# A change to a kernel

A Trainium2 kernel in raw Bass. Each change is traced through the code before it is run; then its result is given, and at the end why.

## The inputs

From the reference program:

~~~python
kernel_name = 'mk_pixart_resid_d1_seqx_r4_2f8f26'
~~~

The reference program's inputs, by name, type and shape:

~~~text
x: float32 [2, 1024, 256]
ctx_1024: float32 [2, 154, 256]
condB_tau: float32 [2]
fside_BxS2_0: float32 [2, 154]
L0_xcond_Wq: float32 [256, 256]
L0_xcond_bq: float32 [256]
L0_xcond_Wk: float32 [256, 256]
L0_xcond_bk: float32 [256]
L0_xcond_Wv: float32 [256, 256]
L0_xcond_bv: float32 [256]
L0_xcond_Wo: float32 [256, 256]
L0_xcond_bo: float32 [256]
L0_ffn_router_w: float32 [256, 8]
L0_ffn_router_b: float32 [8]
L0_ffn_w1: float32 [8, 256, 2048]
L0_ffn_b1: float32 [8, 2048]
L0_ffn_w2: float32 [8, 1024, 256]
L0_ffn_b2: float32 [8, 256]
~~~

## The kernel

This version passes the check below. Parts that the changes do not touch are left out, as marked.

~~~python
from contextlib import ExitStack
import numpy as np
import concourse.bass as bass
from concourse import mybir
ALU = mybir.AluOpType
ACT = mybir.ActivationFunctionType
AX_X = mybir.AxisListType.X
F32 = mybir.dt.float32
BF16 = mybir.dt.bfloat16
I32 = mybir.dt.int32
U32 = mybir.dt.uint32
P = 128
BATCH, SEQ, DIM = 2, 1024, 256
HEADS, HDIM = 16, 16
CTX = 154
CTX_PAD = 160
HEAD_ROWS = 128
REST = CTX - HEAD_ROWS
EXPERTS, HIDDEN = 8, 1024
EPS = 1e-5
SCALE = HDIM ** -0.5
TOKENS = BATCH * SEQ
TILES = TOKENS // P
CHUNK = 512
CHUNKS = TOKENS // CHUNK
TPC = CHUNK // P
KD = DIM // P
GROUPS = HEADS // 4
SLOT_TILES = TOKENS // P + EXPERTS - 1
QUARTERS = 4
HQ = HIDDEN // QUARTERS
KH = HQ // P
HIDDEN_BLOCKS = 2 * KH
BANK = 512
Q_PARTS = (0, 0, 1, 1, 0, 2)
K_PARTS = (0, 1, 0, 1, 2, 0)
SPLIT = len(Q_PARTS) * HDIM
STACK = SPLIT + 3
HEADS_PER_BANK = BANK // CTX
SCORE_BANKS = -(-HEADS // HEADS_PER_BANK)
UNITS_PER_GROUP = 5
UNITS = GROUPS * UNITS_PER_GROUP
EXPERT_W = KD * 2 * HQ + KH * DIM
EARLY_EXPERTS = 2
MAX_AT = 1
UNIT_AT = 3
OUT_PERIOD = 5
TURN_O, NORMALISE, TURN_ON, COPY_ON, PROJECT, RESIDUAL, NORM2, TURN_X2, COPY_X2, ROUTE, LOGITS = 0, 1, 2, 3, 3, 4, 5, 6, 7, 7, 8
Q_AT = {1: (-1, 0), 2: (0, 3), 3: (0, 14)}
PROBS = 6
GATHERS = 4
RING = 3
def constants():
    p = np.arange(P)
    parts = {
        "ident": np.eye(P),
        "upper": (p[:, None] < p[None, :]) * 1.0,
        "slot_in_tile": np.tile(p, (P, 1)),
        "first_expert": np.tile(EXPERTS - np.arange(EXPERTS), (P, 1)),
        "tile_starts": np.tile(np.arange(TILES) * P, (P, 1)),
        "slot_tile": np.tile(np.arange(SLOT_TILES), (P, 1)),
        "tile_of_token": np.tile(np.arange(TILES), (P, 1)),
        "row": p[:, None],
        "one8": np.ones((P, EXPERTS)),
        "spare_row": TOKENS + np.stack([np.tile(p[:, None], (1, SLOT_TILES)),
                                        P * np.arange(SLOT_TILES)[None, :] + p[:, None]], axis=1).reshape(P, -1),
        "carry": np.tile((np.arange(EXPERTS * TILES) % TILES > 0) * 1.0, (P, 1)),
        "minus_head": -1.0 * ((p[:, None] % HEADS == np.arange(HEADS)[None, :]) & (p[:, None] < 3 * HEADS)),
        "rest_rows": ((p[:, None] // 32 == np.arange(4)[None, :]) & (p[:, None] % 32 < REST)) * 1.0,
    }
    at, spans = 0, {}
    for name, a in parts.items():
        spans[name] = (at, at + a.shape[1])
        at += a.shape[1]
    return np.concatenate([np.asarray(a, np.float32) for a in parts.values()], axis=1), spans
CONSTANTS, SPANS = constants()
def build(nc, x, ctx_t, tau, delta, wq, bq, wk, bk, wv, bv, wo, bo, rw, rb, weights, b1, b2, const, ones, out,
          q_parts, k_parts, d_parts, rows):
    ctx = ExitStack()
    early = ExitStack()
    with ctx:
        def sb(name, shape, dt=F32, stack=ctx):
            return stack.enter_context(nc.sbuf_tensor(name, shape, dt))
        def bank(name):
            return ctx.enter_context(nc.psum_tensor(name, [P, BANK], F32))
        def sem(name):
            return ctx.enter_context(nc.semaphore(name))
        consts = sb("consts", [P, CONSTANTS.shape[1]])
        slot_row = sb("slot_row", [P, 2, SLOT_TILES], U32)
        tile_expert = sb("tile_expert", [1, SLOT_TILES], I32)
        def const_of(name):
            return consts[:, SPANS[name][0]:SPANS[name][1]]
        ident = const_of("ident")
        ident_b = sb("ident_b", [P, P], BF16)[:, :]
        b1_sb = sb("b1_sb", [P, QUARTERS * EXPERTS, HIDDEN_BLOCKS])
        sb("first_experts", [P, EARLY_EXPERTS * EXPERT_W], stack=early)
        q_stack = sb("q_stack", [P, 3, HEADS, CHUNK], BF16, early)
        xn = sb("xn", [P, 2, TPC, DIM], stack=early)
        xn_t = sb("xn_t", [P, KD, CHUNK], stack=early)
        q_split = sb("q_split", [P, KD, 3, CHUNK], BF16, early)
        q_rest = sb("q_rest", [P, KD, CHUNK], stack=early)
        k_stack = sb("k_stack", [P, BATCH, HEADS, CTX_PAD], BF16, early)
        minus_max_sel = sb("minus_max_sel", [P, HEADS, HEAD_ROWS], BF16, early)
        minus_max_rest = sb("minus_max_rest", [P, HEADS, 32], BF16, early)
        wq_sb = sb("wq_sb", [P, KD, DIM], stack=early)
        wk_sb = sb("wk_sb", [P, KD, DIM], stack=early)
        wv_sb = sb("wv_sb", [P, KD, DIM], stack=early)
        row_max = sb("row_max", [P, 2, TPC, HEADS], stack=early)
        max_rest = sb("max_rest", [P, TPC, HEADS], stack=early)
        max_split = sb("max_split", [P, TPC, 3, HEADS], BF16, early)
        max_t = sb("max_t", [P, 2, CHUNK], BF16, early)
        v_main = sb("v_main", [P, BATCH, HEADS, 32], stack=early)
        v_rest = sb("v_rest", [P, BATCH, GROUPS, 4, 32], stack=early)
        probs = sb("probs", [P, PROBS, CHUNK], stack=early)
        x_sb = sb("x_sb", [P, TILES, DIM], stack=early)
        attn_t = sb("attn_t", [P, 2, GROUPS, CHUNK], stack=early)
        inverse = sb("inverse", [P, TPC, HEADS], stack=early)
        attn = sb("attn", [P, TPC, DIM], stack=early)
        attn_nt = sb("attn_nt", [P, TPC, KD, P], stack=early)
# ... lines 120 to 127 left out
        bv_sb = sb("bv_sb", [P, DIM], stack=early)
        tau_sb = sb("tau_sb", [P, BATCH], stack=early)
        stats1 = sb("stats1", [P, TILES, 6], stack=early)
        mv1 = sb("mv1", [P, TILES, 2], stack=early)
# ... lines 132 to 141 left out
        setup = early.enter_context(ExitStack())
        v_tmp = sb("v_tmp", [P, BATCH, DIM], stack=setup)
        ctx_sb = sb("ctx_sb", [P, KD, BATCH, CTX_PAD], stack=setup)
        k_full = sb("k_full", [P, KD, BATCH, CTX_PAD], stack=setup)
        k_rest = sb("k_rest", [P, KD, BATCH * CTX_PAD], stack=setup)
# ... lines 147 to 184 left out
        banks = [bank(f"bank{n}") for n in range(8)]
        score_ps, st_ps, o_ps, work_ps = banks[0:2], banks[2:4], banks[4:6], banks[6:8]
        h_ps, y_ps, xin_ps = banks[0:3], banks[3:6], banks[6:8]
        s_consts = sem("s_consts")
# ... lines 189 to 197 left out
        d_stored = sem("d_stored")
        ones_loaded = sem("ones_loaded")
        k_loaded = sem("k_loaded")
        q_stored = sem("q_stored")
        q_loaded = [sem(f"q_loaded{c}") for c in range(CHUNKS)]
        rows_stored = [sem(f"rows_stored{n}") for n in range(TPC)]
        zeros_stored = sem("zeros_stored")
        gathered = [sem(f"gathered{n}") for n in range(GATHERS)]
        s_out = sem("s_out")
        pool_ready = sem("pool_ready")
        sel_ready = sem("sel_ready")
        dve_step = sem("dve_step")
        pool_step = sem("pool_step")
        k_ready = sem("k_ready")
        k_split_done = sem("k_split_done")
        d_split_done = sem("d_split_done")
        v_ready = sem("v_ready")
        v_done = sem("v_done")
        ln1_stats = sem("ln1_stats")
        ln1_done = sem("ln1_done")
# ... lines 218 to 227 left out
        on_copied = sem("on_copied")
        q_high = sem("q_high")
        q_rest_done = sem("q_rest_done")
        q_low = sem("q_low")
        score_ready = sem("score_ready")
        max_done = sem("max_done")
        max_parts = sem("max_parts")
        mt_ready = sem("mt_ready")
        mt_copied = sem("mt_copied")
        st_ready = sem("st_ready")
        probs_ready = sem("probs_ready")
        pv_done = sem("pv_done")
        proj_ready = sem("proj_ready")
        x2_done = sem("x2_done")
        ln2_stats = sem("ln2_stats")
        ln2_done = sem("ln2_done")
        x2t_ready = sem("x2t_ready")
        x2t_copied = sem("x2t_copied")
        logits_ready = sem("logits_ready")
# ... lines 247 to 262 left out
        block = ctx.enter_context(nc.Block())
        def stack_slot(c):
            return (c + 2) % 3
        def out_ps(t):
            n = t % TPC if t >= TILES - TPC else 0
            return (work_ps, score_ps, st_ps, o_ps)[n]
        def slot_used(sem_of, engine, n, j):
            if j < RING:
                back = j + SLOT_TILES - max(i for i in range(SLOT_TILES) if i % RING == j)
            else:
                back = RING
            if not isinstance(n, int) or n >= back:
                engine.wait_ge(sem_of, n - back + 1)
        def due(c, i, step):
            return [TPC * (c - 1) + n for n in range(TPC) if c >= 1 and i == OUT_PERIOD * n + step]
        def q_due(c, i, step):
            return [chunk for chunk, at in Q_AT.items() if (c, i) == (at[0], at[1] + step)]
        STEPS = SCORE_BANKS * TPC
        @block.sync
        def _(sp):
            sp.dma_start(x_sb[:, 0:TPC, :], x[0:CHUNK, :].rearrange("(t p) d -> p t d", p=P)).then_inc(s_x[0], 16)
            sp.dma_start(consts[:, :], const).then_inc(s_consts, 16)
            for dst, src in ((ctx_sb[:, :, :, :].rearrange("p k b s -> p (k b) s"), ctx_t),
                             (wk_sb[:, :, :], wk.rearrange("(k p) n -> p k n", p=P)),
                             (bk_sb[:, :], bk),
                             (tau_sb[:, :], tau.rearrange("(o b) -> o b", o=1).to_broadcast([P, BATCH])),
                             (wv_sb[:, :, :], wv.rearrange("(k p) n -> p k n", p=P)),
                             (bv_sb[:, :], bv.rearrange("(o n) -> o n", o=1).to_broadcast([P, DIM]))):
                sp.dma_start(dst, src).then_inc(s_kv_inputs, 16)
            sp.dma_start(delta_sb[:, :], delta).then_inc(s_delta, 16)
            sp.dma_start(wq_sb[:, :, :], wq.rearrange("(k p) n -> p k n", p=P)).then_inc(s_q_weights, 16)
            sp.dma_start(bq_sb[:, :], bq).then_inc(s_q_weights, 16)
            for c in range(1, CHUNKS):
                sp.dma_start(x_sb[:, TPC * c:TPC * (c + 1), :],
                             x[CHUNK * c:CHUNK * (c + 1), :].rearrange("(t p) d -> p t d", p=P)).then_inc(s_x[c], 16)
            sp.dma_start(wo_sb[:, :, :], wo.rearrange("(k p) n -> p k n", p=P)).then_inc(s_out_weights, 16)
            sp.dma_start(bo_sb[:, :], bo.rearrange("(o n) -> o n", o=1).to_broadcast([P, DIM])).then_inc(s_out_weights, 16)
            sp.dma_start(rw_sb[:, :, :], rw.rearrange("(k p) n -> p k n", p=P)).then_inc(s_out_weights, 16)
            sp.dma_start(rb_sb[:, :], rb.rearrange("(o n) -> o n", o=1).to_broadcast([P, EXPERTS])).then_inc(s_out_weights, 16)
            sp.dma_start(b1_sb[:, :, :], b1.rearrange("p (e m) -> p e m", m=HIDDEN_BLOCKS)).then_inc(s_biases, 16)
            for n in range(3):
                sp.dma_start(q_stack[SPLIT:STACK, n, :, :].rearrange("p h s -> p (h s)"), ones).then_inc(ones_loaded, 16)
            sp.wait_ge(pool_ready, 1)
            sp.dma_start(rows[TOKENS:TOKENS + P, :], row_buf[:, 0, :]).then_inc(zeros_stored, 16)
            sp.wait_ge(d_split_done, 1)
            sp.dma_start(d_parts.rearrange("b w s -> b (w s)"),
                         delta_split[:, :, :].rearrange("b w s -> b (w s)")).then_inc(d_stored, 16)
            sp.wait_ge(k_split_done, 1)
            sp.dma_start(k_parts.rearrange("(m p) w s -> p m (w s)", p=P),
                         k_split[:, :, :, :].rearrange("p m w s -> p m (w s)")).then_inc(k_stored, 16)
            sp.wait_ge(d_stored, 16)
            sp.wait_ge(pool_ready, 3)
            for b in range(BATCH):
                src = d_parts[b].rearrange("w (o s) -> w o s", o=1).to_broadcast([3, HEADS, CTX])
                sp.dma_start(k_stack[SPLIT:STACK, b, :, 0:CTX], src).then_inc(k_loaded, 16)
            sp.wait_ge(k_stored, 16)
            for b in range(BATCH):
                for n, part in enumerate(K_PARTS):
                    src = k_parts[:, part, CTX_PAD * b:CTX_PAD * b + CTX].rearrange("(h d) s -> d h s", d=HDIM)
                    sp.dma_start(k_stack[HDIM * n:HDIM * (n + 1), b, :, 0:CTX], src).then_inc(k_loaded, 16)
            def regroup_q(c):
                sp.wait_ge(q_low, c + 1)
                sp.dma_start(q_parts[c].rearrange("(m p) w s -> p m (w s)", p=P),
                             q_split[:, :, :, :].rearrange("p m w s -> p m (w s)")).then_inc(q_stored, 16)
                sp.wait_ge(q_stored, 16 * (c + 1))
                if c >= 3:
                    sp.wait_ge(st_ready, UNITS * (c - 2))
                for n, part in enumerate(Q_PARTS):
                    src = q_parts[c][:, part, :].rearrange("(h d) s -> d h s", d=HDIM)
                    sp.dma_start(q_stack[HDIM * n:HDIM * (n + 1), stack_slot(c), :, :], src).then_inc(q_loaded[c], 16)
            def store_rows(t):
                sp.wait_ge(ln2_done, t + 1)
                sp.dma_start(rows[P * t:P * (t + 1), :], row_buf[:, t % TPC, :]).then_inc(rows_stored[t % TPC], 16)
            def load_experts(q, first, last):
                for e in range(first, last):
                    sp.dma_start(w_sb[:, (q % 2) * EXPERTS + e, :], weights[q, :, e, :]).then_inc(s_quarter[q], 16)
            regroup_q(0)
            for c in range(-1, CHUNKS):
# ... lines 341 to 345 left out
                if c == CHUNKS - 1:
                    sp.wait_ge(st_ready, UNITS * c)
                    load_experts(0, EARLY_EXPERTS, EXPERTS - 1)
                if c >= 1:
                    for t in range(TPC):
                        store_rows(TPC * (c - 1) + t)
            sp.wait_ge(st_ready, UNITS * CHUNKS)
            load_experts(0, EXPERTS - 1, EXPERTS)
            for t in range(TILES - TPC, TILES):
                store_rows(t)
            sp.wait_ge(pv_done, UNITS * CHUNKS)
            sp.dma_start(b2_sb[:, :, :].rearrange("p e n -> p (e n)"),
                         b2.rearrange("(o n) -> o n", o=1).to_broadcast([P, EXPERTS * DIM])).then_inc(s_biases, 16)
            for q in range(QUARTERS):
                if q == 1:
# ... lines 361 to 364 left out
                    sp.wait_ge(y_ready, SLOT_TILES * (q - 1))
                    load_experts(q, 0, EXPERTS)
                sp.wait_ge(s_quarter[q], 16 * EXPERTS)
                sp.sem_inc(quarter_ready, 1)
            sp.sem_inc(quarter_ready, 1)
        @block.gpsimd
        def _(pool):
            pool.memset(row_buf[:, 0, :], 0.0).then_inc(pool_ready, 1)
            pool.memset(minus_half[:, :], -0.5).then_inc(pool_ready, 1)
            pool.memset(k_stack[:, :, :, CTX:CTX_PAD], 0.0).then_inc(pool_ready, 1)
            pool.memset(v_main[:, :, :, :], 0.0).then_inc(pool_ready, 1)
            pool.memset(v_rest[:, :, :, :, :], 0.0).then_inc(pool_ready, 1)
            pool.memset(max_t[:, :, :], 0.0).then_inc(pool_ready, 1)
            def power(var, rstd, mv, t0, n, signal):
                pool.tensor_scalar(var[:, t0:t0 + n], mv[:, t0:t0 + n, 1], EPS, None, ALU.add).then_inc(pool_step, 1)
                count[0] += 1
                pool.wait_ge(pool_step, count[0])
                pool.tensor_tensor(rstd[:, t0:t0 + n], var[:, t0:t0 + n], minus_half[:, 0:n],
                                   ALU.pow).then_inc(signal, 1)
            count = [0]
            def power1(c):
                pool.wait_ge(ln1_stats, c + 1)
                if c == 0:
                    pool.wait_ge(pool_ready, 2)
                power(var1, rstd1, mv1, TPC * c, TPC, rstd1_done)
            def add_bo(c):
                pool.wait_ge(ln1_done, c + 1)
                if c == 0:
                    pool.wait_ge(s_out_weights, 64)
                at = x_sb[:, TPC * c:TPC * (c + 1), :]
                pool.tensor_tensor(at, at, bo_sb[:, :].rearrange("p (o n) -> p o n", o=1).to_broadcast([P, TPC, DIM]),
                                   ALU.add).then_inc(x_biased, 1)
            def power2(t):
                pool.wait_ge(ln2_stats, t + 1)
                power(var2, rstd2, mv2, t, 1, rstd2_done)
            power1(0)
# ... lines 401 to 413 left out
            for t in range(TILES - TPC, TILES):
                power2(t)
            pool.wait_ge(routed, 2)
            pool.wait_ge(zeros_stored, 16)
            for n in range(TPC):
                pool.wait_ge(rows_stored[n], 16 * CHUNKS)
            def gather(j):
                if j >= GATHERS:
                    pool.wait_ge(xin_ready, j - GATHERS + 1)
                    pool.wait_ge(y_started, j - GATHERS + 1)
                pool.indirect_dma_start(slot_in[:, j % GATHERS, :], None, rows,
                                        bass.IndirectOffsetOnAxis(slot_row[:, 0, j:j + 1], 0)).then_inc(gathered[j % GATHERS], 16)
            for j in range(GATHERS):
                gather(j)
            pool.wait_ge(s_biases, 32)
            for j in range(SLOT_TILES):
                expert = pool.value_load(tile_expert[0:1, j:j + 1], min_val=0, max_val=EXPERTS - 1)
                pool.wait_ge(gathered[j % GATHERS], 16 * (j // GATHERS + 1))
                pool.tensor_tensor(y_acc[:, j, :], slot_in[:, j % GATHERS, DIM:2 * DIM],
                                   b2_sb[:, bass.ds(expert, 1), :].rearrange("p o n -> p (o n)"),
# ... lines 434 to 436 left out
            for j in range(SLOT_TILES):
                pool.wait_ge(y_added, SLOT_TILES * (QUARTERS - 1) + j + 1)
                pool.indirect_dma_start(out, bass.IndirectOffsetOnAxis(slot_row[:, 1, j:j + 1], 0), y_acc[:, j, :],
                                        None).then_inc(s_out, 16)
            pool.wait_ge(s_out, 16 * SLOT_TILES)
        @block.tensor
        def _(pe):
            pe.wait_ge(s_consts, 16)
            pe.wait_ge(s_kv_inputs, 96)
            for m in range(KD):
                for k in range(KD):
                    ins = pe.matmul(score_ps[m][:, 0:BATCH * CTX_PAD], wk_sb[:, k, P * m:P * (m + 1)],
                                    ctx_sb[:, k, :, :].rearrange("p b s -> p (b s)"), start=(k == 0), stop=(k == KD - 1))
                ins.then_inc(k_ready, 1)
            for b in range(BATCH):
                for k in range(KD):
                    ins = pe.matmul(st_ps[b][:, 0:DIM], ctx_sb[:, k, b, 0:HEAD_ROWS], wv_sb[:, k, :],
                                    start=(k == 0), stop=(k == KD - 1))
                ins.then_inc(v_ready, 1)
                for j in range(4):
                    for k in range(KD):
                        ins = pe.matmul(o_ps[b][32 * j:32 * j + 32, 0:DIM], ctx_sb[:, k, b, HEAD_ROWS:CTX_PAD],
                                        wv_sb[:, k, :], start=(k == 0), stop=(k == KD - 1))
                ins.then_inc(v_ready, 1)
            def turn_x(c):
                pe.wait_ge(ln1_done, c + 1)
                if c >= 1:
                    pe.wait_ge(q_rest_done, KD * c)
                if c >= 2:
                    pe.wait_ge(mt_copied, 1)
                for k in range(KD):
                    for t in range(TPC):
                        ins = pe.transpose(work_ps[k][:, P * t:P * (t + 1)], xn[:, c % 2, t, P * k:P * (k + 1)], ident)
                    ins.then_inc(xt_ready, 1)
            def project_q(c):
                pe.wait_ge(xt_copied, KD * (c + 1))
                if c == 0:
                    pe.wait_ge(s_q_weights, 32)
                for m in range(KD):
                    for k in range(KD):
                        ins = pe.matmul(work_ps[m][:, :], wq_sb[:, k, P * m:P * (m + 1)], xn_t[:, k, :],
                                        start=(k == 0), stop=(k == KD - 1))
                    ins.then_inc(q_ready, 1)
            def scores(c, i):
                n = STEPS * c + i
                if n == 0:
                    pe.wait_ge(pool_ready, 6)
                    pe.wait_ge(ones_loaded, 48)
                    pe.wait_ge(k_loaded, 16 * BATCH * (len(K_PARTS) + 1))
                    pe.wait_ge(k_split_done, 1)
                if i == 0:
                    pe.wait_ge(q_loaded[c], 16 * len(Q_PARTS))
                if n >= 2:
                    pe.wait_ge(max_done, n - 1)
                t, first = i // SCORE_BANKS, HEADS_PER_BANK * (i % SCORE_BANKS)
                for h in range(first, min(first + HEADS_PER_BANK, HEADS)):
                    at = CTX * (h - first)
                    ins = pe.matmul(score_ps[n % 2][:, at:at + CTX], q_stack[0:STACK, stack_slot(c), h, P * t:P * (t + 1)],
                                    k_stack[0:STACK, c // 2, h, 0:CTX], start=True, stop=True)
                ins.then_inc(score_ready, 1)
            def turn_max(c):
                pe.wait_ge(max_parts, c + 1)
                if c >= 2:
                    pe.wait_ge(x2t_copied, TPC * (c - 1))
                pe.wait_ge(q_rest_done, KD * (CHUNKS if c >= 1 else 2))
                turned = work_ps[1][0:3 * HEADS, 0:CHUNK // 2].bitcast(BF16)
                for t in range(TPC):
                    ins = pe.transpose(turned[:, P * t:P * (t + 1)],
                                       max_split[:, t, :, :].rearrange("p w h -> p (w h)"), ident_b)
                ins.then_inc(mt_ready, 1)
            def scores_t(c, u):
                n = UNITS * c + u
                if n == 0:
                    pe.wait_ge(sel_ready, 2)
                    pe.wait_ge(v_done, 3 * BATCH + 2)
                if u == 0:
                    pe.wait_ge(mt_copied, c + 1)
                if n >= 2:
                    pe.wait_ge(probs_ready, n - 1)
                g, j = u // UNITS_PER_GROUP, u % UNITS_PER_GROUP - 1
                if j < 0:
                    for j in range(4):
                        h = 4 * g + j
                        o = st_ps[n % 2][32 * j:32 * j + 32, :]
                        pe.matmul(o, k_stack[0:STACK, c // 2, h, HEAD_ROWS:CTX_PAD], q_stack[0:STACK, stack_slot(c), h, :],
                                  start=True, stop=False)
                        ins = pe.matmul(o, minus_max_rest[:, h, :], max_t[:, c % 2, :], start=False, stop=True)
                else:
                    h = 4 * g + j
                    pe.matmul(st_ps[n % 2][:, :], k_stack[0:STACK, c // 2, h, 0:HEAD_ROWS],
                              q_stack[0:STACK, stack_slot(c), h, :], start=True, stop=False)
                    ins = pe.matmul(st_ps[n % 2][:, :], minus_max_sel[:, h, :], max_t[:, c % 2, :], start=False, stop=True)
                ins.then_inc(st_ready, 1)
            def values_rest(c, g):
                group = GROUPS * c + g
                pe.wait_ge(probs_ready, UNITS_PER_GROUP * group + 1)
                if group >= 2:
                    pe.wait_ge(o_copied, group - 1)
                pe.matmul(o_ps[group % 2][:, :], v_rest[:, c // 2, g, :, :].rearrange("p j n -> p (j n)"),
                          probs[:, UNITS_PER_GROUP * group % PROBS, :], start=True, stop=False,
                          skip_group_check=True).then_inc(pv_done, 1)
            def values(c, g):
                group = GROUPS * c + g
                n = UNITS_PER_GROUP * group + 1
                pe.wait_ge(probs_ready, n + 4)
                for j in range(4):
                    pe.matmul(o_ps[group % 2][32 * j:32 * j + 32, :], v_main[:, c // 2, 4 * g + j, :],
                              probs[:, (n + j) % PROBS, :], start=False, stop=True,
                              skip_group_check=True).then_inc(pv_done, 1)
            def turn_o(t):
                c = t // TPC
# ... lines 548 to 552 left out
                if c == CHUNKS - 1:
                    pe.wait_ge(max_done, STEPS * CHUNKS)
                    pe.wait_ge(probs_ready, UNITS * CHUNKS)
                pe.wait_ge(q_rest_done, KD * CHUNKS)
                for g in range(GROUPS):
# ... lines 558 to 560 left out
            def turn_on(t):
                pe.wait_ge(on_ready, t + 1)
                if 1 <= t <= TILES - TPC:
                    pe.wait_ge(x2t_copied, t)
                pe.wait_ge(mt_copied, min(t // TPC + 2, CHUNKS))
                for k in range(KD):
                    ins = pe.transpose(out_ps(t)[1][:, P * k:P * (k + 1)], attn[:, t % TPC, P * k:P * (k + 1)], ident)
                ins.then_inc(on_turned, 1)
            def project_out(t):
                pe.wait_ge(on_copied, t + 1)
                if t % TPC > 0 and t < TILES - TPC:
                    pe.wait_ge(logits_done, t)
                if t == 0:
                    pe.wait_ge(s_out_weights, 64)
                for k in range(KD):
                    ins = pe.matmul(out_ps(t)[0][:, 0:DIM], attn_nt[:, t % TPC, k, :], wo_sb[:, k, :],
                                    start=(k == 0), stop=(k == KD - 1))
                ins.then_inc(proj_ready, 1)
            def turn_x2(t):
                pe.wait_ge(ln2_done, t + 1)
                for k in range(KD):
                    ins = pe.transpose(out_ps(t)[1][:, P * k:P * (k + 1)], row_buf[:, t % TPC, P * k:P * (k + 1)], ident)
                ins.then_inc(x2t_ready, 1)
            def route(t):
                pe.wait_ge(x2t_copied, t + 1)
                if t % TPC < TPC - 1 and t < TILES - TPC:
                    pe.wait_ge(on_ready, t + 2)
                else:
                    pe.wait_ge(x2_done, t + 1)
                for k in range(KD):
                    ins = pe.matmul(out_ps(t)[0][:, 0:EXPERTS], x2n_t[:, t % TPC, k, :], rw_sb[:, k, :],
                                    start=(k == 0), stop=(k == KD - 1))
                ins.then_inc(logits_ready, 1)
# ... lines 594 to 621 left out
            hot = onehot_b[:, :, :].rearrange("p t e -> p (t e)")
            pe.matmul(score_ps[0][:, 0:TILES * EXPERTS], upper_b[:, :], hot, start=True, stop=True).then_inc(count_ready, 1)
            pe.matmul(score_ps[1][:, 0:TILES * EXPERTS], ones_b[:, :], hot, start=True, stop=True).then_inc(count_ready, 1)
            pe.wait_ge(hots_done, 1)
            for t in range(TILES):
# ... lines 627 to 630 left out
            def load_expert(j):
                experts[j] = pe.value_load(tile_expert[0:1, j:j + 1], min_val=0, max_val=EXPERTS - 1)
            def turn_in(j):
                pe.wait_ge(gathered[j % GATHERS], 16 * (j // GATHERS + 1))
                if j >= 2:
                    pe.wait_ge(xin_copied, j - 1)
                for k in range(KD):
                    ins = pe.transpose(xin_ps[j % 2][:, P * k:P * (k + 1)], slot_in[:, j % GATHERS, P * k:P * (k + 1)], ident)
                ins.then_inc(xin_ready, 1)
            def up(n, j):
                slot_used(biased, pe, n, j)
                pe.wait_ge(w1_moved, n + 1)
                for m in range(HIDDEN_BLOCKS):
                    for k in range(KD):
                        ins = pe.matmul(h_ps[j % RING][:, P * m:P * (m + 1)], w1_now[:, j % RING, k, P * m:P * (m + 1)],
                                        slot_xt[:, j, k, :], start=(k == 0), stop=(k == KD - 1))
                ins.then_inc(h_ready, 1)
            def down(n, j, buffer):
                slot_used(y_added, pe, n, j)
                pe.wait_ge(u_ready, n + 1)
                for k in range(KH):
                    at = KD * 2 * HQ + k * DIM
                    ins = pe.matmul(y_ps[j % RING][:, 0:DIM], act_ut[:, j % RING, k, :],
                                    w_sb[:, bass.ds(buffer + experts[j], 1), at:at + DIM].rearrange("p o n -> p (o n)"),
                                    start=(k == 0), stop=(k == KH - 1))
                ins.then_inc(y_ready, 1)
# ... lines 657 to 680 left out
        def _(act):
            def copy_xt(c):
                for k in range(KD):
                    act.wait_ge(xt_ready, KD * c + k + 1)
                    if c >= 1 and k == 0:
                        act.wait_ge(q_ready, KD * c)
                    act.activation(xn_t[:, k, :], work_ps[k][:, :], ACT.Copy).then_inc(xt_copied, 1)
            def q_highs(c):
                if c == 0:
                    act.wait_ge(s_q_weights, 32)
                for m in range(KD):
                    act.wait_ge(q_ready, KD * c + m + 1)
                    if c >= 1 and m == 0:
                        act.wait_ge(q_stored, 16 * c)
                    act.activation(q_split[:, m, 0, :], work_ps[m][:, :], ACT.Identity,
                                   bias=bq_sb[:, m:m + 1]).then_inc(q_high, 1)
            def copy_max(c):
                act.wait_ge(mt_ready, c + 1)
                if c == 0:
                    act.wait_ge(pool_ready, 6)
                if c >= 2:
                    act.wait_ge(st_ready, UNITS * (c - 1))
                act.activation(max_t[0:3 * HEADS, c % 2, :], work_ps[1][0:3 * HEADS, 0:CHUNK // 2].bitcast(BF16),
                               ACT.Copy).then_inc(mt_copied, 1)
            def exps(c, u):
                n = UNITS * c + u
                act.wait_ge(st_ready, n + 1)
                if n >= PROBS:
                    act.wait_ge(pv_done, n - PROBS + 1)
                act.activation(probs[:, n % PROBS, :], st_ps[n % 2][:, :], ACT.Exp, scale=SCALE).then_inc(probs_ready, 1)
            def copy_o(c, g):
                group = GROUPS * c + g
                act.wait_ge(pv_done, UNITS_PER_GROUP * (group + 1))
                if c >= 2:
                    act.wait_ge(o_turned, TPC * (c - 1))
                act.activation(attn_t[:, c % 2, g, :], o_ps[group % 2][:, :], ACT.Copy).then_inc(o_copied, 1)
            def copy_on(t):
                act.wait_ge(on_turned, t + 1)
                if t >= TPC:
                    act.wait_ge(proj_ready, t - TPC + 1)
                act.activation(attn_nt[:, t % TPC, :, :].rearrange("p k n -> p (k n)"), out_ps(t)[1][:, 0:DIM],
                               ACT.Copy).then_inc(on_copied, 1)
            def copy_x2(t):
                act.wait_ge(x2t_ready, t + 1)
                if t >= TPC:
                    act.wait_ge(logits_ready, t - TPC + 1)
                act.activation(x2n_t[:, t % TPC, :, :].rearrange("p k n -> p (k n)"), out_ps(t)[1][:, 0:DIM],
                               ACT.Copy).then_inc(x2t_copied, 1)
            copy_xt(0)
            q_highs(0)
            for c in range(-1, CHUNKS):
                for i in range(STEPS):
                    for t in due(c, i, COPY_ON):
                        copy_on(t)
                    for t in due(c, i, COPY_X2):
                        copy_x2(t)
                    if c >= 0 and i == MAX_AT + 1:
                        copy_max(c)
                    for chunk in q_due(c, i, 0):
                        copy_xt(chunk)
                    for chunk in q_due(c, i, 1):
                        q_highs(chunk)
                    unit = i - UNIT_AT
                    if c >= 0 and 0 <= unit < UNITS:
                        exps(c, unit)
                    if c >= 0 and 1 <= unit <= UNITS and unit % UNITS_PER_GROUP == 0:
                        copy_o(c, unit // UNITS_PER_GROUP - 1)
            for copy in (copy_on, copy_x2):
                for t in range(TILES - TPC, TILES):
                    copy(t)
            def copy_in(j):
                act.wait_ge(xin_ready, j + 1)
                act.activation(slot_xt[:, j, :, :].rearrange("p k n -> p (k n)"), xin_ps[j % 2][:, 0:DIM],
                               ACT.Copy).then_inc(xin_copied, 1)
            def move_w1(n, j, buffer):
                slot_used(h_ready, act, n, j)
                act.activation(w1_now[:, j % RING, :, :].rearrange("p k n -> p (k n)"),
                               w_sb[:, bass.ds(buffer + experts[j], 1), 0:KD * 2 * HQ].rearrange("p o n -> p (o n)"),
                               ACT.Copy).then_inc(w1_moved, 1)
            def gates(n, j):
                slot_used(u_ready, act, n, j)
                act.wait_ge(biased, n + 1)
                act.activation(gate[:, j % RING, :, :], hidden[:, j % RING, KH:2 * KH, :], ACT.Sigmoid).then_inc(gate_ready, 1)
            def load_expert(j):
                experts[j] = act.value_load(tile_expert[0:1, j:j + 1], min_val=0, max_val=EXPERTS - 1)
            experts = [None] * SLOT_TILES
            act.wait_ge(routed, 2)
            load_expert(0)
# ... lines 769 to 794 left out
        def _(dve):
            count = [0]
            def step(ins):
                ins.then_inc(dve_step, 1)
                count[0] += 1
            def settle():
                dve.wait_ge(dve_step, count[0])
            def split3(full, rest, high, mid, low, signal):
                settle()
                step(dve.tensor_copy(high, full))
                settle()
                step(dve.tensor_tensor(rest, full, high, ALU.subtract))
                settle()
                step(dve.tensor_copy(mid, rest))
                settle()
                dve.tensor_tensor(low, rest, mid, ALU.subtract).then_inc(signal, 1)
            def stats1_of(c):
                dve.wait_ge(s_x[c], 16)
                for t in range(TPC * c, TPC * (c + 1)):
                    step(dve.bn_stats(stats1[:, t, :], x_sb[:, t, :]))
                settle()
                for t in range(TPC * c, TPC * (c + 1)):
                    ins = dve.bn_aggr(mv1[:, t, :], stats1[:, t, :])
                ins.then_inc(ln1_stats, 1)
            def norm1(c):
                dve.wait_ge(rstd1_done, c + 1)
                if c >= 2:
                    dve.wait_ge(xt_ready, KD * (c - 1))
                for t in range(TPC):
                    n = TPC * c + t
                    ins = dve.tensor_scalar(xn[:, c % 2, t, :], x_sb[:, n, :], mv1[:, n, 0:1], rstd1[:, n:n + 1],
                                            ALU.subtract, ALU.mult)
                ins.then_inc(ln1_done, 1)
            def rest_of_q(c):
                for m in range(KD):
                    dve.wait_ge(q_high, KD * c + m + 1)
                    dve.scalar_tensor_tensor(q_rest[:, m, :], work_ps[m][:, :], bq_sb[:, m:m + 1], q_split[:, m, 0, :],
                                             ALU.add, ALU.subtract).then_inc(q_rest_done, 1)
                dve.wait_ge(q_rest_done, KD * (c + 1))
                step(dve.tensor_copy(q_split[:, :, 1, :], q_rest[:, :, :]))
                settle()
                dve.tensor_tensor(q_split[:, :, 2, :], q_rest[:, :, :], q_split[:, :, 1, :],
                                  ALU.subtract).then_inc(q_low, 1)
# ... lines 838 to 845 left out
            for m in range(KD):
                dve.wait_ge(k_ready, m + 1)
                for b in range(BATCH):
                    step(dve.tensor_scalar(k_full[:, m, b, :], score_ps[m][:, CTX_PAD * b:CTX_PAD * (b + 1)],
                                           bk_sb[:, m:m + 1], tau_sb[:, b:b + 1], ALU.add, ALU.mult))
            split3(k_full[:, :, :, :].rearrange("p m b s -> p m (b s)"), k_rest[:, :, :], k_split[:, :, 0, :],
                   k_split[:, :, 1, :], k_split[:, :, 2, :], k_split_done)
            rest_of_q(0)
            dve.wait_ge(pool_ready, 5)
            dve.wait_ge(s_consts, 16)
            mask = const_of("rest_rows")
            for b in range(BATCH):
                dve.wait_ge(v_ready, 2 * b + 1)
                dve.tensor_tensor(v_main[:, b, :, 0:HDIM], st_ps[b][:, 0:DIM].rearrange("p (h d) -> p h d", d=HDIM),
                                  bv_sb[:, :].rearrange("p (h d) -> p h d", d=HDIM), ALU.add).then_inc(v_done, 1)
                dve.wait_ge(v_ready, 2 * b + 2)
                step(dve.tensor_tensor(v_tmp[:, b, :], o_ps[b][:, 0:DIM], bv_sb[:, :], ALU.add))
                settle()
                wide = mask.rearrange("p (o j q) -> p o j q", o=1, q=1).to_broadcast([P, GROUPS, 4, HDIM])
                dve.tensor_tensor(v_rest[:, b, :, :, 0:HDIM],
                                  v_tmp[:, b, :].rearrange("p (g j d) -> p g j d", g=GROUPS, j=4), wide,
                                  ALU.mult).then_inc(v_done, 1)
                dve.tensor_copy(v_rest[:, b, :, :, HDIM],
                                mask.rearrange("p (o j) -> p o j", o=1).to_broadcast([P, GROUPS, 4])).then_inc(v_done, 1)
            dve.memset(v_main[:, :, :, HDIM:HDIM + 1], 1.0).then_inc(v_done, 1)
            dve.tensor_copy(ident_b, ident).then_inc(v_done, 1)
            sel = const_of("minus_head").rearrange("p (h o) -> p h o", o=1)
            dve.tensor_copy(minus_max_sel[:, :, :], sel.to_broadcast([P, HEADS, HEAD_ROWS])).then_inc(sel_ready, 1)
            step(dve.memset(minus_max_rest[:, :, :], 0.0))
            settle()
            dve.tensor_copy(minus_max_rest[:, :, 0:REST], sel.to_broadcast([P, HEADS, REST])).then_inc(sel_ready, 1)
            step(dve.tensor_copy(upper_b[:, :], const_of("upper")))
            step(dve.memset(ones_b[:, :], 1.0))
            def maxes(c, i):
                n = STEPS * c + i
                t, first = i // SCORE_BANKS, HEADS_PER_BANK * (i % SCORE_BANKS)
                k = min(HEADS_PER_BANK, HEADS - first)
                dve.wait_ge(score_ready, n + 1)
                dve.tensor_reduce(row_max[:, c % 2, t, first:first + k],
                                  score_ps[n % 2][:, 0:k * CTX].rearrange("p (h s) -> p h s", s=CTX), AX_X,
                                  ALU.max).then_inc(max_done, 1)
            def split_max(c):
                dve.wait_ge(max_done, STEPS * (c + 1))
                if c >= 1:
                    dve.wait_ge(mt_ready, c)
                split3(row_max[:, c % 2, :, :], max_rest[:, :, :], max_split[:, :, 0, :], max_split[:, :, 1, :],
                       max_split[:, :, 2, :], max_parts)
            def normalise(t):
# ... lines 894 to 899 left out
                dve.tensor_tensor(attn[:, t % TPC, :].rearrange("p (h d) -> p h d", d=HDIM), o[:, :, 0:HDIM],
                                  inverse[:, t % TPC, :].rearrange("p (h o) -> p h o", o=1).to_broadcast([P, HEADS, HDIM]),
                                  ALU.mult).then_inc(on_ready, 1)
            def residual(t):
# ... lines 904 to 916 left out
            def norm2(t):
                dve.wait_ge(rstd2_done, t + 1)
                dve.tensor_scalar(row_buf[:, t % TPC, 0:DIM], row_buf[:, t % TPC, DIM:2 * DIM], mv2[:, t, 0:1],
                                  rstd2[:, t:t + 1], ALU.subtract, ALU.mult).then_inc(ln2_done, 1)
            def logits_of(t):
                dve.wait_ge(logits_ready, t + 1)
                if t == 0:
                    dve.wait_ge(s_out_weights, 64)
                dve.tensor_tensor(logits[:, t, :], out_ps(t)[0][:, 0:EXPERTS], rb_sb[:, :], ALU.add).then_inc(logits_done, 1)
# ... lines 926 to 943 left out
            def wide_e(ap):
                return ap.rearrange("p (t o) -> p t o", o=1).to_broadcast([P, TILES, EXPERTS])
            def row_e(ap):
                return ap.rearrange("p (o e) -> p o e", o=1).to_broadcast([P, TILES, EXPERTS])
# ... lines 948 to 986 left out
            def wide_j(ap):
                return ap.rearrange("p (t o) -> p t o", o=1).to_broadcast([P, TILES, SLOT_TILES])
            def row_j(ap):
                return ap.rearrange("p (o j) -> p o j", o=1).to_broadcast([P, TILES, SLOT_TILES])
# ... lines 991 to 1015 left out
            settle()
            dve.tensor_scalar(tile_expert[:, :], expert_f[0:1, :], float(EXPERTS - 1), None, ALU.min).then_inc(routed, 1)
            dve.wait_ge(info_ready, 1)
            step(dve.tensor_copy(flat(slot_info[:, :, :]), st_ps[0][:, 0:3 * SLOT_TILES]))
# ... lines 1020 to 1023 left out
            def both(ap):
                return ap.rearrange("p (o j) -> p o j", o=1).to_broadcast([P, 2, SLOT_TILES])
# ... lines 1026 to 1030 left out
            def bias(n, j, first):
                slot_used(u_ready, dve, n, j)
                dve.wait_ge(h_ready, n + 1)
                b1_now = b1_sb[:, bass.ds(first + experts[j], 1), :].rearrange("p o (m n) -> p (o m) n", n=1)
                dve.tensor_tensor(hidden[:, j % RING, :, :], h_ps[j % RING][:, :].rearrange("p (m n) -> p m n", n=P),
                                  b1_now.to_broadcast([P, HIDDEN_BLOCKS, P]), ALU.add).then_inc(biased, 1)
            def gated(n, j):
                slot_used(y_ready, dve, n, j)
                dve.wait_ge(gate_ready, n + 1)
                dve.tensor_tensor(act_ut[:, j % RING, :, :], hidden[:, j % RING, 0:KH, :], gate[:, j % RING, :, :],
                                  ALU.mult).then_inc(u_ready, 1)
            def add_y(n, j, known=None):
                dve.wait_ge(y_ready, n + 1)
                if known is not None and known < SLOT_TILES:
                    dve.wait_ge(y_started, j + 1)
                dve.tensor_tensor(y_acc[:, j, :], y_ps[j % RING][:, 0:DIM], y_acc[:, j, :], ALU.add).then_inc(y_added, 1)
# ... lines 1047 to 1070 left out
def kernel(**inputs):
    import concourse.bacc as _bacc
    from concourse.bass_utils import run_bass_kernel_spmd as _run
    a = {name: np.ascontiguousarray(value) for name, value in inputs.items()}
    ctx_t = np.zeros((BATCH, DIM, CTX_PAD), np.float32)
    ctx_t[:, :, :CTX] = a["ctx_1024"].transpose(0, 2, 1)
    w1 = a["L0_ffn_w1"].reshape(EXPERTS, KD, P, 2, QUARTERS, HQ).transpose(4, 2, 0, 1, 3, 5)
    w2 = a["L0_ffn_w2"].reshape(EXPERTS, QUARTERS, KH, P, DIM).transpose(1, 3, 0, 2, 4)
    arrays = {
        "x": a["x"].reshape(TOKENS, DIM),
        "ctx_t": ctx_t.reshape(BATCH, KD, P, CTX_PAD).transpose(2, 1, 0, 3).reshape(P, KD * BATCH, CTX_PAD),
        "tau": a["condB_tau"],
        "delta": a["fside_BxS2_0"],
        "wq": a["L0_xcond_Wq"].T, "bq": a["L0_xcond_bq"].reshape(KD, P).T,
        "wk": a["L0_xcond_Wk"].T, "bk": a["L0_xcond_bk"].reshape(KD, P).T,
        "wv": a["L0_xcond_Wv"].T, "bv": a["L0_xcond_bv"],
        "wo": a["L0_xcond_Wo"].T, "bo": a["L0_xcond_bo"],
        "rw": a["L0_ffn_router_w"], "rb": a["L0_ffn_router_b"],
        "weights": np.concatenate([w1.reshape(QUARTERS, P, EXPERTS, -1), w2.reshape(QUARTERS, P, EXPERTS, -1)], axis=3),
        "b1": a["L0_ffn_b1"].reshape(EXPERTS, 2, QUARTERS, KH, P).transpose(4, 2, 0, 1, 3).reshape(P, -1),
        "b2": a["L0_ffn_b2"].reshape(-1),
        "const": CONSTANTS,
        "ones": np.ones((STACK - SPLIT, HEADS * CHUNK), mybir.dt.np(BF16)),
    }
    nc = _bacc.Bacc("TRN2", target_bir_lowering=False, num_devices=1)
    feeds, args = {}, []
    for name, value in arrays.items():
        value = np.ascontiguousarray(value)
        feeds[f"in_{name}_dram"] = value
        args.append(nc.dram_tensor(f"in_{name}_dram", value.shape, mybir.dt.from_np(value.dtype), kind="ExternalInput").ap())
    args.append(nc.dram_tensor("out_dram", (TOKENS + P * SLOT_TILES, DIM), F32, kind="ExternalOutput").ap())
    args.append(nc.dram_tensor("q_parts", (CHUNKS, DIM, 3, CHUNK), BF16).ap())
    args.append(nc.dram_tensor("k_parts", (DIM, 3, BATCH * CTX_PAD), BF16).ap())
    args.append(nc.dram_tensor("d_parts", (BATCH, 3, CTX), BF16).ap())
    args.append(nc.dram_tensor("rows", (TOKENS + P, 2 * DIM), F32).ap())
    build(nc, *args)
    r = _run(nc, [feeds], core_ids=[0])
    return r.results[0]["out_dram"][:TOKENS].reshape(BATCH, SEQ, DIM)
~~~

## The check

Each version is built for the chip and then run in the instruction-level simulator with its race detector on. The run must end, and the outputs must be finite and agree with the reference within bounds. A version can fail by a data race, a semaphore race, a deadlock, NaN or inf, wrong values, a read of memory that it has not written, or a refusal by the build. The simulator fills memory that was never written with NaN and refuses most reads of bytes that still belong to an earlier tile.

## Change 1, to the kernel above

~~~diff
--- before.py
+++ after.py
@@ -36,13 +36,14 @@
 K_PARTS = (0, 1, 0, 1, 2, 0)
 SPLIT = len(Q_PARTS) * HDIM
 STACK = SPLIT + 3
+STACK_T = STACK + 3
 HEADS_PER_BANK = BANK // CTX
 SCORE_BANKS = -(-HEADS // HEADS_PER_BANK)
 UNITS_PER_GROUP = 5
 UNITS = GROUPS * UNITS_PER_GROUP
 EXPERT_W = KD * 2 * HQ + KH * DIM
 EARLY_EXPERTS = 2
-MAX_AT = 1
+MAX_AT = 0
 UNIT_AT = 3
 OUT_PERIOD = 5
 TURN_O, NORMALISE, TURN_ON, COPY_ON, PROJECT, RESIDUAL, NORM2, TURN_X2, COPY_X2, ROUTE, LOGITS = 0, 1, 2, 3, 3, 4, 5, 6, 7, 7, 8
@@ -65,7 +66,6 @@
         "spare_row": TOKENS + np.stack([np.tile(p[:, None], (1, SLOT_TILES)),
                                         P * np.arange(SLOT_TILES)[None, :] + p[:, None]], axis=1).reshape(P, -1),
         "carry": np.tile((np.arange(EXPERTS * TILES) % TILES > 0) * 1.0, (P, 1)),
-        "minus_head": -1.0 * ((p[:, None] % HEADS == np.arange(HEADS)[None, :]) & (p[:, None] < 3 * HEADS)),
         "rest_rows": ((p[:, None] // 32 == np.arange(4)[None, :]) & (p[:, None] % 32 < REST)) * 1.0,
     }
     at, spans = 0, {}
@@ -74,7 +74,7 @@
         at += a.shape[1]
     return np.concatenate([np.asarray(a, np.float32) for a in parts.values()], axis=1), spans
 CONSTANTS, SPANS = constants()
-def build(nc, x, ctx_t, tau, delta, wq, bq, wk, bk, wv, bv, wo, bo, rw, rb, weights, b1, b2, const, ones, out,
+def build(nc, x, ctx_t, tau, delta, wq, bq, wk, bk, wv, bv, wo, bo, rw, rb, weights, b1, b2, const, ones, minus_ones, out,
           q_parts, k_parts, d_parts, rows):
     ctx = ExitStack()
     early = ExitStack()
@@ -100,8 +100,6 @@
         q_split = sb("q_split", [P, KD, 3, CHUNK], BF16, early)
         q_rest = sb("q_rest", [P, KD, CHUNK], stack=early)
         k_stack = sb("k_stack", [P, BATCH, HEADS, CTX_PAD], BF16, early)
-        minus_max_sel = sb("minus_max_sel", [P, HEADS, HEAD_ROWS], BF16, early)
-        minus_max_rest = sb("minus_max_rest", [P, HEADS, 32], BF16, early)
         wq_sb = sb("wq_sb", [P, KD, DIM], stack=early)
         wk_sb = sb("wk_sb", [P, KD, DIM], stack=early)
         wv_sb = sb("wv_sb", [P, KD, DIM], stack=early)
@@ -205,7 +203,6 @@
         gathered = [sem(f"gathered{n}") for n in range(GATHERS)]
         s_out = sem("s_out")
         pool_ready = sem("pool_ready")
-        sel_ready = sem("sel_ready")
         dve_step = sem("dve_step")
         pool_step = sem("pool_step")
         k_ready = sem("k_ready")
@@ -234,6 +231,7 @@
         max_parts = sem("max_parts")
         mt_ready = sem("mt_ready")
         mt_copied = sem("mt_copied")
+        max_loaded = sem("max_loaded")
         st_ready = sem("st_ready")
         probs_ready = sem("probs_ready")
         pv_done = sem("pv_done")
@@ -302,6 +300,8 @@
             sp.dma_start(b1_sb[:, :, :], b1.rearrange("p (e m) -> p e m", m=HIDDEN_BLOCKS)).then_inc(s_biases, 16)
             for n in range(3):
                 sp.dma_start(q_stack[SPLIT:STACK, n, :, :].rearrange("p h s -> p (h s)"), ones).then_inc(ones_loaded, 16)
+            sp.dma_start(k_stack[STACK:STACK_T, :, :, :].rearrange("p b h s -> p (b h s)"),
+                         minus_ones).then_inc(ones_loaded, 16)
             sp.wait_ge(pool_ready, 1)
             sp.dma_start(rows[TOKENS:TOKENS + P, :], row_buf[:, 0, :]).then_inc(zeros_stored, 16)
             sp.wait_ge(d_split_done, 1)
@@ -371,10 +371,9 @@
         def _(pool):
             pool.memset(row_buf[:, 0, :], 0.0).then_inc(pool_ready, 1)
             pool.memset(minus_half[:, :], -0.5).then_inc(pool_ready, 1)
-            pool.memset(k_stack[:, :, :, CTX:CTX_PAD], 0.0).then_inc(pool_ready, 1)
+            pool.memset(k_stack[0:STACK, :, :, CTX:CTX_PAD], 0.0).then_inc(pool_ready, 1)
             pool.memset(v_main[:, :, :, :], 0.0).then_inc(pool_ready, 1)
             pool.memset(v_rest[:, :, :, :, :], 0.0).then_inc(pool_ready, 1)
-            pool.memset(max_t[:, :, :], 0.0).then_inc(pool_ready, 1)
             def power(var, rstd, mv, t0, n, signal):
                 pool.tensor_scalar(var[:, t0:t0 + n], mv[:, t0:t0 + n, 1], EPS, None, ALU.add).then_inc(pool_step, 1)
                 count[0] += 1
@@ -480,8 +479,8 @@
             def scores(c, i):
                 n = STEPS * c + i
                 if n == 0:
-                    pe.wait_ge(pool_ready, 6)
-                    pe.wait_ge(ones_loaded, 48)
+                    pe.wait_ge(pool_ready, 5)
+                    pe.wait_ge(ones_loaded, 64)
                     pe.wait_ge(k_loaded, 16 * BATCH * (len(K_PARTS) + 1))
                     pe.wait_ge(k_split_done, 1)
                 if i == 0:
@@ -507,25 +506,20 @@
             def scores_t(c, u):
                 n = UNITS * c + u
                 if n == 0:
-                    pe.wait_ge(sel_ready, 2)
                     pe.wait_ge(v_done, 3 * BATCH + 2)
                 if u == 0:
-                    pe.wait_ge(mt_copied, c + 1)
+                    pe.wait_ge(max_loaded, 3 * 16 * (c + 1))
                 if n >= 2:
                     pe.wait_ge(probs_ready, n - 1)
                 g, j = u // UNITS_PER_GROUP, u % UNITS_PER_GROUP - 1
                 if j < 0:
                     for j in range(4):
-                        h = 4 * g + j
-                        o = st_ps[n % 2][32 * j:32 * j + 32, :]
-                        pe.matmul(o, k_stack[0:STACK, c // 2, h, HEAD_ROWS:CTX_PAD], q_stack[0:STACK, stack_slot(c), h, :],
-                                  start=True, stop=False)
-                        ins = pe.matmul(o, minus_max_rest[:, h, :], max_t[:, c % 2, :], start=False, stop=True)
+                        ins = pe.matmul(st_ps[n % 2][32 * j:32 * j + 32, :],
+                                        k_stack[0:STACK_T, c // 2, 4 * g + j, HEAD_ROWS:CTX_PAD],
+                                        q_stack[0:STACK_T, stack_slot(c), 4 * g + j, :], start=True, stop=True)
                 else:
-                    h = 4 * g + j
-                    pe.matmul(st_ps[n % 2][:, :], k_stack[0:STACK, c // 2, h, 0:HEAD_ROWS],
-                              q_stack[0:STACK, stack_slot(c), h, :], start=True, stop=False)
-                    ins = pe.matmul(st_ps[n % 2][:, :], minus_max_sel[:, h, :], max_t[:, c % 2, :], start=False, stop=True)
+                    ins = pe.matmul(st_ps[n % 2][:, :], k_stack[0:STACK_T, c // 2, 4 * g + j, 0:HEAD_ROWS],
+                                    q_stack[0:STACK_T, stack_slot(c), 4 * g + j, :], start=True, stop=True)
                 ins.then_inc(st_ready, 1)
             def values_rest(c, g):
                 group = GROUPS * c + g
@@ -696,12 +690,15 @@
                                    bias=bq_sb[:, m:m + 1]).then_inc(q_high, 1)
             def copy_max(c):
                 act.wait_ge(mt_ready, c + 1)
-                if c == 0:
-                    act.wait_ge(pool_ready, 6)
                 if c >= 2:
-                    act.wait_ge(st_ready, UNITS * (c - 1))
+                    act.wait_ge(max_loaded, 3 * 16 * (c - 1))
                 act.activation(max_t[0:3 * HEADS, c % 2, :], work_ps[1][0:3 * HEADS, 0:CHUNK // 2].bitcast(BF16),
                                ACT.Copy).then_inc(mt_copied, 1)
+            def load_max(c):
+                act.wait_ge(mt_copied, c + 1)
+                for part in range(3):
+                    act.dma_start(q_stack[STACK + part:STACK + part + 1, stack_slot(c), :, :],
+                                  max_t[HEADS * part:HEADS * (part + 1), c % 2, :]).then_inc(max_loaded, 16)
             def exps(c, u):
                 n = UNITS * c + u
                 act.wait_ge(st_ready, n + 1)
@@ -736,6 +733,7 @@
                         copy_x2(t)
                     if c >= 0 and i == MAX_AT + 1:
                         copy_max(c)
+                        load_max(c)
                     for chunk in q_due(c, i, 0):
                         copy_xt(chunk)
                     for chunk in q_due(c, i, 1):
@@ -869,11 +867,6 @@
                                 mask.rearrange("p (o j) -> p o j", o=1).to_broadcast([P, GROUPS, 4])).then_inc(v_done, 1)
             dve.memset(v_main[:, :, :, HDIM:HDIM + 1], 1.0).then_inc(v_done, 1)
             dve.tensor_copy(ident_b, ident).then_inc(v_done, 1)
-            sel = const_of("minus_head").rearrange("p (h o) -> p h o", o=1)
-            dve.tensor_copy(minus_max_sel[:, :, :], sel.to_broadcast([P, HEADS, HEAD_ROWS])).then_inc(sel_ready, 1)
-            step(dve.memset(minus_max_rest[:, :, :], 0.0))
-            settle()
-            dve.tensor_copy(minus_max_rest[:, :, 0:REST], sel.to_broadcast([P, HEADS, REST])).then_inc(sel_ready, 1)
             step(dve.tensor_copy(upper_b[:, :], const_of("upper")))
             step(dve.memset(ones_b[:, :], 1.0))
             def maxes(c, i):
@@ -1091,6 +1084,8 @@
         "b2": a["L0_ffn_b2"].reshape(-1),
         "const": CONSTANTS,
         "ones": np.ones((STACK - SPLIT, HEADS * CHUNK), mybir.dt.np(BF16)),
+        "minus_ones": np.tile(np.where(np.arange(CTX_PAD) < CTX, -1.0, 0.0).astype(mybir.dt.np(BF16)),
+                              (STACK_T - STACK, BATCH * HEADS)),
     }
     nc = _bacc.Bacc("TRN2", target_bir_lowering=False, num_devices=1)
     feeds, args = {}, []
~~~

### Trace

1. The hunks, in order.
   - `STACK_T = STACK + 3`. With SPLIT = 96 and STACK = 99, this is 102.
   - `MAX_AT` goes from 1 to 0.
   - `minus_head` leaves the constants (16 columns, 64 B).
   - `build` gains `minus_ones`.
   - `minus_max_sel` and `minus_max_rest` go (4096 B + 1024 B per partition).
   - Semaphore `sel_ready` goes and `max_loaded` comes.
   - SP loads `minus_ones` into k_stack partitions 99..101, `ones_loaded` +16.
   - The Pool pad memset is limited to 0:99. The `max_t` memset goes.
   - `scores` waits 5 and 64 instead of 6 and 48.
   - `scores_t` waits `max_loaded` and issues one matmul with K = 102 where there were two.
   - `copy_max` has a new reuse wait. `load_max` adds three ACT DMAs per chunk.
   - The DVE building of the selectors goes.
   - The host gains the `minus_ones` array.

2. Argument order and shape. `minus_ones` follows `ones` in `arrays`, and `out` is appended next, matching the signature. `np.tile` of 160 values by (3, 32) gives [3, 5120]. The destination `"p b h s -> p (b h s)"` is [3, 2·16·160 = 5120], both bf16. This agrees.

3. Arithmetic. `max_split` is turned as `"p w h -> p (w h)"`, so row 16w + h holds part w of head h. `load_max` takes rows 16·part..16·part+15 and lays 16 runs of 512 along partition 99+part, whose free dims are [16 heads, 512]. Head h thus lands in slot h. The old selector had -1 at `p % HEADS == h`, p < 48: the same three products. For the rest block, columns 128..153 carry -1 and 154..159 carry 0, as `0:REST` with a zeroed tail did. Pad scores are 0, exp gives 1, and `v_rest` is masked there. The values are equal up to summation order.

4. Could K = 102 read unwritten bytes? k_stack 0..95 and 96..98, columns 0:154, come from the `k_loaded` DMAs. Pad columns of 0..98 come from the memset, third of five Pool increments. Partitions 99..101 come whole from `minus_ones`. PE waits `pool_ready` 5, `ones_loaded` 64 (three ones DMAs plus one) and `k_loaded` in `scores` at n = 0, before any `scores_t` of chunk 0, which needs all maxima of that chunk. q_stack 99..101 is covered by `max_loaded` 48(c+1). `scores` still reads only 0:STACK, so it never touches the late rows. `max_t` rows 48..127 stay unwritten, but only 0..47 are now read. All is covered.

5. Do the memset and the `minus_ones` DMA collide? They write 0..98 and 99..101, which are disjoint. The `regroup_q` DMAs write 0..95 and `ones` writes 96..98, disjoint from `load_max`. No collision.

6. Does `load_max` overwrite a q_stack slot still read? Slots are (c+2)%3: chunk 0 → 2, 1 → 0, 2 → 1, 3 → 2. At c = 3 rows 99..101 of slot 2 were last read by `scores_t(0, ·)`. ACT has already passed `st_ready` 20 in `exps(0, 19)`, many steps earlier. DMA writes therefore follow those reads. Chunks 0 to 2 meet a slot whose rows 99..101 have no earlier reader.

7. Is the DMA's source ready? `act.wait_ge(mt_copied, c + 1)` precedes the DMAs and is attached to the activation's completion. The reverse hazard is `copy_max(2)` overwriting half 0 of `max_t`, read by `load_max(0)`: it waits `max_loaded` 48. `copy_max(3)` waits 96.

8. Can different increments meet those waits? The Trainium skill's DMA page warns that DMAs in flight sharing one semaphore can fill each other's count. For c = 0 the three DMAs end at 48, and PE waits for the full 48. Chunk 1's DMAs are issued only after ACT passes `exps(0, 19)`, which needs `st_ready` 20, signalled after PE passed 48. So 48 is complete before the next group starts. In the middle, `copy_max(2)` waits 48 when 96 has already been established through `exps(1, ·)`. Last, PE waits 192 = 4·48. The groups never overlap, and this closes.

9. MAX_AT = 0. STEPS is 6·4 = 24. ACT now does `copy_max` and `load_max` at i = 1, with exps at i = 3..22. work_ps[1] users around it:
   - `turn_max(0)` needs `q_rest_done` 4 (chunks 0 and 1), both produced by iteration -1.
   - `turn_max(1)` needs 8; chunk 3 starts at (0, 14).
   - `turn_max(2)` needs `x2t_copied` 4; the last `copy_x2` of iteration 1 is at i = 15 + 7 = 22.
   - Afterwards `turn_on(t)` at i = 2 waits `mt_copied` c+1, and `turn_x(2)` at (0, 3) waits `mt_copied` 1.

   ACT reaches `copy_max` before the copies those steps need, so no cycle appears on ACT. The PE and DVE step loops are left out, so where `split_max` stands, and turn_max's place beside `scores` and `turn_o` at i = 0, cannot be checked. `split_max(c)` itself needs the maxima of chunk c and, for c >= 1, `mt_ready` c.

10. Removed DVE code. `v_done` still totals 3·2 + 2 = 8, as PE waits. The `sel_ready` wait went with its two increments. One `step`/`settle` pair vanished consistently from `count`. Every printed `pool_ready` wait asks at most 5.

11. Space and overlays. Buffers after k_stack move 5120 B lower against the late buffers. From the base of `first_experts` (12288 B), q_stack spans 12288..61440. Experts 2..6 load to 12288..43008, inside slots 0 and 1 (ending at 45056), after `st_ready` 60. Expert 7 goes to 43008..49152, touching slot 2 only after `st_ready` 80. These addresses assume that w_sb starts at that base, its allocation being left out. The new rows share those slots and `scores_t` reads them before these waits pass. The second half of w_sb ends at 98304; it used to end on `minus_max_sel` and now covers `wq_sb` and `wk_sb` (94208..98304), last read in the q projections of iteration 0 and in the setup. Placement of the other late buffers is left out; printed writes such as `b2_sb` wait `pv_done` 80, and the gathers wait for all stored rows. No overlap shows.

12. Legality. The matmuls start at partition 0 with 102 rows, the output at 32j or the full bank. Both operands are bf16 and N = 512 fits a bank. DMAs may start at partition 99 or 16. The skill restricts an SBUF operand to partitions from dim 0: source dim 0 is 16 partitions and destination dim 0 is one, with later steps inside its 8192-element run, so it is not the mis-addressed form. The shapes [1, 16, 512] and [16, 512] hold 8192 elements each; the Trainium skill does not say whether the ranks must match. That remains a small doubt.

13. Weighing. Every new read has a writer and a full-count wait. The riskiest new access is PE reading q_stack 99..101 behind the ACT DMAs, closed by `pe.wait_ge(max_loaded, 3 * 16 * (c + 1))` with groups that never overlap. The remaining doubts are the unprinted step loops at MAX_AT = 0, the shifted overlays and the unequal DMA ranks. The forecast is that the version passes.

Verdict before the run: it passes the check (chance of passing: 77 in 100).

### Result

The version passed the check.

## Why change 1 passed

A near version failed with a data race:

~~~text
RaceCondition: Single-core race (core 0)
WRITE(k_stack) without proper synchronization with prior op WRITE(k_stack) which is Pool instruction #7, but this WRITE is only synchronized with Pool instructions through #4. The current op is SDMA packets on HWDGE queue of SP (qSPDynamicHW) engines 0,1,2 (#22 on engine 0).
Prior Instruction I-226 :  PL Memset out=[dt.bfloat16@k_stack_set+154:[[5120, 128], [160, 32], [1, 6]]] mode=Const constant=0  update:S[pool_ready]++1
[cut]
~~~

From that version to this one:

~~~diff
--- before.py
+++ after.py
@@ -75,5 +75,5 @@
     return np.concatenate([np.asarray(a, np.float32) for a in parts.values()], axis=1), spans
 CONSTANTS, SPANS = constants()
-def build(nc, x, ctx_t, tau, delta, wq, bq, wk, bk, wv, bv, wo, bo, rw, rb, weights, b1, b2, const, ones, out,
+def build(nc, x, ctx_t, tau, delta, wq, bq, wk, bk, wv, bv, wo, bo, rw, rb, weights, b1, b2, const, ones, minus_ones, out,
           q_parts, k_parts, d_parts, rows):
     ctx = ExitStack()
@@ -300,7 +300,7 @@
             sp.dma_start(b1_sb[:, :, :], b1.rearrange("p (e m) -> p e m", m=HIDDEN_BLOCKS)).then_inc(s_biases, 16)
             for n in range(3):
-                sp.dma_start(q_stack[SPLIT:STACK, n, :, :].rearrange("p h s -> p (h s)"), ones[0]).then_inc(ones_loaded, 16)
+                sp.dma_start(q_stack[SPLIT:STACK, n, :, :].rearrange("p h s -> p (h s)"), ones).then_inc(ones_loaded, 16)
             sp.dma_start(k_stack[STACK:STACK_T, :, :, :].rearrange("p b h s -> p (b h s)"),
-                         ones[1, :, 0:BATCH * HEADS * CTX_PAD]).then_inc(ones_loaded, 16)
+                         minus_ones).then_inc(ones_loaded, 16)
             sp.wait_ge(pool_ready, 1)
             sp.dma_start(rows[TOKENS:TOKENS + P, :], row_buf[:, 0, :]).then_inc(zeros_stored, 16)
@@ -372,5 +372,5 @@
             pool.memset(row_buf[:, 0, :], 0.0).then_inc(pool_ready, 1)
             pool.memset(minus_half[:, :], -0.5).then_inc(pool_ready, 1)
-            pool.memset(k_stack[:, :, :, CTX:CTX_PAD], 0.0).then_inc(pool_ready, 1)
+            pool.memset(k_stack[0:STACK, :, :, CTX:CTX_PAD], 0.0).then_inc(pool_ready, 1)
             pool.memset(v_main[:, :, :, :], 0.0).then_inc(pool_ready, 1)
             pool.memset(v_rest[:, :, :, :, :], 0.0).then_inc(pool_ready, 1)
@@ -1084,5 +1084,7 @@
         "b2": a["L0_ffn_b2"].reshape(-1),
         "const": CONSTANTS,
-        "ones": np.concatenate([np.full((1, STACK - SPLIT, HEADS * CHUNK), v, mybir.dt.np(BF16)) for v in (1, -1)]),
+        "ones": np.ones((STACK - SPLIT, HEADS * CHUNK), mybir.dt.np(BF16)),
+        "minus_ones": np.tile(np.where(np.arange(CTX_PAD) < CTX, -1.0, 0.0).astype(mybir.dt.np(BF16)),
+                              (STACK_T - STACK, BATCH * HEADS)),
     }
     nc = _bacc.Bacc("TRN2", target_bir_lowering=False, num_devices=1)
~~~

The easiest place to break is the pad of the new rows: k_stack partitions 99..101, columns 154..159. Two queues could write it, Pool with its pad memset and SP with the new load, which SP issues before its first `sp.wait_ge(pool_ready, 1)`. Here `pool.memset(k_stack[0:STACK, :, :, CTX:CTX_PAD], 0.0)` stops at partition 98, and `minus_ones` brings its own zeros for the pad. Each byte therefore has one writer, and PE waits for both: `pool_ready` 5 and `ones_loaded` 64.

The near version cleared `k_stack[:, :, :, CTX:CTX_PAD]` and loaded full rows of -1 from `ones[1, :, 0:BATCH * HEADS * CTX_PAD]`. The message names the memset, 128 partitions of 32 runs of 6 elements at +154, and a k_stack write on SP's queue. Three engines agree with a three-partition load, and of SP's three-partition loads of k_stack only the new one reaches columns 154..159, so the pair is this one. The deciding rule comes from the message: two writes of the same bytes need an ordering.

The kernel before the change also cleared all partitions. There every SP load of k_stack ended at column `0:CTX`, so it never met the pad, and those loads also followed `sp.wait_ge(pool_ready, 3)`.

The reads of the maxima rows are held by `pe.wait_ge(max_loaded, 3 * 16 * (c + 1))`.

The trace in hindsight. The forecast was right. Step 5 decided it: memset on 0..98, load on 99..101, no shared byte. Step 4 added PE's waits for both, and step 8 showed that the groups of three DMAs on `max_loaded` never overlap, since `exps(0, 19)` lies between the first two.

Step 9 rested partly on the left-out PE and DVE step loops, and step 11 on the left-out allocation of w_sb and the other late buffers. The result settles for the checker that `MAX_AT = 0` makes no deadlock, that the moved buffers give no race, and that the builder accepts the `load_max` DMAs with their unequal ranks. A chip run is not run.

To carry over. When rows are added to a buffer and loaded by DMA, check whether an existing whole-partition memset also covers part of them, and either order the two writes or make them disjoint with the fill value supplied in the load.
